# A change to a kernel

A Trainium2 kernel in raw Bass. Each change is traced through the code before it is run; then its result is given, and at the end why.

## The inputs

From the reference program:

~~~python
kernel_name = 'mk_dlrm_tower_d1_rec_r8_f6beb6'
~~~

The reference program's inputs, by name, type and shape:

~~~text
dense_ctx: float32 [2048, 16]
ids: int32 [2048, 40]
tbl_0: float32 [1250, 32]
tbl_1: float32 [1250, 32]
tbl_2: float32 [1000, 32]
tbl_3: float32 [1000, 32]
tbl_4: float32 [125000, 32]
tbl_5: float32 [125000, 32]
tbl_6: float32 [1250, 32]
tbl_7: float32 [12500, 32]
tbl_8: float32 [12500, 32]
tbl_9: float32 [125000, 32]
tbl_10: float32 [1000, 32]
tbl_11: float32 [1000, 32]
tbl_12: float32 [125000, 32]
tbl_13: float32 [1250, 32]
tbl_14: float32 [1000, 32]
tbl_15: float32 [1250, 32]
tbl_16: float32 [12500, 32]
tbl_17: float32 [1000, 32]
tbl_18: float32 [1250, 32]
tbl_19: float32 [1000, 32]
tbl_20: float32 [12500, 32]
tbl_21: float32 [1000, 32]
tbl_22: float32 [12500, 32]
tbl_23: float32 [1250, 32]
tbl_24: float32 [1000, 32]
tbl_25: float32 [12500, 32]
tbl_26: float32 [12500, 32]
tbl_27: float32 [1000, 32]
tbl_28: float32 [125000, 32]
tbl_29: float32 [12500, 32]
tbl_30: float32 [1000, 32]
tbl_31: float32 [1000, 32]
tbl_32: float32 [12500, 32]
tbl_33: float32 [12500, 32]
tbl_34: float32 [1000, 32]
tbl_35: float32 [1000, 32]
tbl_36: float32 [1250, 32]
tbl_37: float32 [125000, 32]
tbl_38: float32 [12500, 32]
tbl_39: float32 [12500, 32]
W_top1: float32 [32, 512]
b_top1: float32 [512]
W_top2: float32 [512, 256]
b_top2: float32 [256]
W_top3: float32 [256, 1]
L0_rec_W: float32 [780, 32, 32]
L0_rec_dense_w: float32 [780, 16]
L0_rec_dense_b: float32 [16]
L0_rec_gamma: float32 [16]
L0_rec_beta: float32 [16]
~~~

## The kernel

This version passes the check below.

~~~python
import concourse.bass as bass
from concourse import mybir
from contextlib import ExitStack
F32 = mybir.dt.float32
F32R = mybir.dt.float32r
I32 = mybir.dt.int32
ALU = mybir.AluOpType
ACT = mybir.ActivationFunctionType
P = 128
FIELDS = 40
E = 32
GROUP = 4
GROUPS = FIELDS // GROUP
D = 16
QUADS = 4
LN_EPS = 1e-3
BS = 256
BT = BS // P
TILES = [(g, w) for g in range(GROUPS) for w in range(g + 1)]
NT = len(TILES)
TILE_MOVERS = [range(GROUP * g + (w == g), GROUP * (g + 1)) for g, w in TILES]
RING = 5
assert NT % RING == 0
TILES_BEFORE = [g * (g + 1) // 2 for g in range(GROUPS + 1)]
UNITS_IN = [len(movers) for movers in TILE_MOVERS]
UNITS_BEFORE = [sum(UNITS_IN[:i]) for i in range(NT + 1)]
UNITS = UNITS_BEFORE[NT]
PIECES = 21
PIECE = UNITS // PIECES * P
assert UNITS % PIECES == 0
CONTRACT_LAG = 3
SPLIT_AFTER = {49: 0, 51: 1, 53: 2, 2: 3, 6: 4, 11: 5, 16: 6, 22: 7, 30: 8, 39: 9}
FRONT_AFTER = {51: 0, 53: 1, 0: 2, 4: 3, 8: 4, 13: 5, 18: 6, 24: 7, 32: 8, 41: 9}
PIECES_BEFORE = (8, 7, 6)
assert len(PIECES_BEFORE) == sum(g < TILES[i][0] for i, g in SPLIT_AFTER.items())
assert sum(PIECES_BEFORE) == PIECES
FRONTS_FIRST = sum(g < TILES[i][0] for i, g in FRONT_AFTER.items())
HIGH_FIRST = 3
COPY_H_AFTER = CONTRACT_LAG - 1
MLP_AFTER = {6: "center", 10: "variance", 17: "up_0", 19: "up_1", 21: "up_2", 23: "up_3"}
MLP_AFTER.update({26 + 2 * c: f"middle_{c}" for c in range(8)})
MLP_AFTER[44] = "out"
MLP_NORM_AFTER = 13
STORED_AFTER = 50
MLP_STAGES = len(MLP_AFTER)
XS_RING = 2
MOVERS_RING = 4
def interaction_tower(nc, ids, tables, w_units, dw, dense_b, gamma, beta, ctx_t,
                      w1, b1, w2, b2, w3, out):
    B = ids.shape[0]
    BLOCKS = B // BS
    H1, H2 = w2.shape
    M1, M2 = H1 // P, H2 // P
    C = w1.shape[0]
    assert BLOCKS >= 4 and BLOCKS % 2 == 0 and M1 == 4 and M2 == 2
    with ExitStack() as ctx:
        def sb(name, shape, dt=F32):
            return ctx.enter_context(nc.sbuf_tensor(name, shape, dt))
        def sem(name):
            return ctx.enter_context(nc.semaphore(name))
        w_split = sb("w_split", [P, UNITS * P], F32R)
        dw_sb = sb("dw_sb", [P, UNITS, D])
        windows = sb("windows", [P, 2, GROUPS, BS])
        movers = sb("movers", [P, MOVERS_RING, GROUP, BS], F32R)
        x_nat = sb("x_nat", [P, GROUPS, BT, GROUP * E])
        x_split = sb("x_split", [P, XS_RING, BT, GROUP, 2, E], F32R)
        products = sb("products", [P, RING, GROUP, BS])
        ids_sb = sb("ids_sb", [P, 2, BT, FIELDS], I32)
        identity = sb("identity", [P, P])
        identity_r = sb("identity_r", [P, P], F32R)
        centering = sb("centering", [P, D])
        averaging = sb("averaging", [D, D])
        db_sb, gamma_sb, beta_sb = sb("db_sb", [P, 1]), sb("gamma_sb", [D, 1]), sb("beta_sb", [D, 1])
        w1_sb = sb("w1_sb", [C, H1])
        w2_sb = sb("w2_sb", [P, M1, H2])
        w3_sb = sb("w3_sb", [P, M2])
        b1_sb, b2_sb = sb("b1_sb", [P, M1]), sb("b2_sb", [P, M2])
        h_sb = sb("h_sb", [P, BS])
        sq_sb, std_sb = sb("sq_sb", [D, BS]), sb("std_sb", [D, BS])
        rstd_sb = sq_sb
        eps_sb = sb("eps_sb", [D, 1])
        z_cat = sb("z_cat", [C, 2, BS])
        a1 = sb("a1", [P, M1, BS])
        a2 = a1[:, 0:M2, :]
        y_sb = sb("y_sb", [1, BS])
        flats = [windows[0:64, 1, :, :].rearrange("p u b -> p (u b)"),
                 products[0:64, :, :, :].rearrange("p r u b -> p (r u b)")]
        staging = [flat[:, s * PIECE:(s + 1) * PIECE]
                   for flat, size in zip(flats, (GROUPS * BS, RING * GROUP * BS))
                   for s in range(size // PIECE)]
        STAGES = len(staging)
        t_ps = ctx.enter_context(nc.psum_tensor("t_ps", [P, 2, GROUP, BS], F32))
        mover_ps = ctx.enter_context(nc.psum_tensor("mover_ps", [P, 2, BS], F32))
        window_ps = ctx.enter_context(nc.psum_tensor("window_ps", [P, 2 * BS], F32))
        h_ps = ctx.enter_context(nc.psum_tensor("h_ps", [P, 2 * BS], F32))
        mlp_ps = ctx.enter_context(nc.psum_tensor("mlp_ps", [P, 2, BS], F32))
        weights_in = [sem(f"weights_in{s}") for s in range(len(staging))]
        dense_in = sem("dense_in")
        params_in = sem("params_in")
        ids_in = [sem(f"ids_in{s}") for s in range(2)]
        context_in = [sem(f"context_in{s}") for s in range(2)]
        gathered = [sem(f"gathered{g}") for g in range(GROUPS)]
        high_weights = sem("high_weights")
        low_weights = sem("low_weights")
        constants = sem("constants")
        identity_rounded = sem("identity_rounded")
        high_split = sem("high_split")
        low_split = sem("low_split")
        h_cleared = sem("h_cleared")
        movers_transposed = sem("movers_transposed")
        windows_transposed = sem("windows_transposed")
        movers_ready = sem("movers_ready")
        windows_ready = sem("windows_ready")
        t_ready = sem("t_ready")
        multiplied = sem("multiplied")
        contracted = sem("contracted")
        h_copied = sem("h_copied")
        mlp_mm = sem("mlp_mm")
        mlp_act = sem("mlp_act")
        normed = sem("normed")
        out_done = sem("out_done")
        block = ctx.enter_context(nc.Block())
        class Step:
            def __init__(self, k, half, parity, first=False, last=False):
                self.k, self.half, self.parity, self.first, self.last = k, half, parity, first, last
            def before(self):
                return Step(self.k - 1, self.half - (1 - self.parity), 1 - self.parity)
            def after(self):
                return Step(self.k + 1, self.half + self.parity, 1 - self.parity)
        def each_block(engine, emit):
            emit(Step(0, 0, 0, first=True))
            with engine.Fori(0, BLOCKS // 2 - 1) as i:
                emit(Step(2 * i + 1, i, 1))
                emit(Step(2 * i + 2, i + 1, 0))
            emit(Step(BLOCKS - 1, BLOCKS // 2 - 1, 1, last=True))
        def for_next(i, g):
            return g < TILES[i][0]
        def movers_slot(b, g):
            return (GROUPS * b.parity + g) % MOVERS_RING
        def t_slot(b, i):
            return (NT * b.parity + i) % 2
        def pieces_before(g):
            return range(sum(PIECES_BEFORE[:g]), sum(PIECES_BEFORE[:g + 1]))
        ACT_STEPS = 8
        NORM_STEPS = 3
        @block.sync
        def _(sp):
            for piece in range(PIECES):
                s = piece % STAGES
                if piece >= STAGES:
                    sp.wait_ge(high_weights, piece - STAGES + 1)
                    sp.wait_ge(low_weights, piece - STAGES + 1)
                for copy in range(2):
                    sp.dma_start(staging[s][copy * E:(copy + 1) * E, :],
                                 w_units[:, piece * PIECE:(piece + 1) * PIECE]).then_inc(weights_in[s], 16)
                if piece == STAGES - 1:
                    for s in range(GROUP):
                        sp.dma_start(dw_sb[s * E:(s + 1) * E, :, :],
                                     dw[s:s + 1, :, :].broadcast_to([E, UNITS, D])).then_inc(dense_in, 16)
            sp.wait_ge(h_cleared, 2)
            for dst, src in ((db_sb, dense_b), (gamma_sb, gamma), (beta_sb, beta)):
                sp.dma_start(dst[0:D, :], src.rearrange("(d o) -> d o", o=1)).then_inc(params_in, 16)
            sp.dma_start(w1_sb[:, :], w1).then_inc(params_in, 16)
            sp.dma_start(w2_sb[:, :, :], w2.rearrange("(m p) n -> p m n", p=P)).then_inc(params_in, 16)
            sp.dma_start(w3_sb[:, :], w3).then_inc(params_in, 16)
            sp.dma_start(b1_sb[:, :], b1).then_inc(params_in, 16)
            sp.dma_start(b2_sb[:, :], b2).then_inc(params_in, 16)
        @block.gpsimd
        def _(pool):
            pool.memset(identity[:], 0.0).then_inc(constants, 1)
            pool.memset(centering[:], -1.0 / D).then_inc(constants, 1)
            pool.memset(averaging[:], 1.0 / D).then_inc(constants, 1)
            pool.memset(eps_sb[:], LN_EPS).then_inc(constants, 1)
            to_be_read = [pool.alloc_register(f"to_be_read{s}") for s in range(2)]
            pool.reg_mov(to_be_read[0], 1)
            def finish_constants():
                pool.wait_ge(constants, 4)
                pool.affine_select(out=identity[:], in_=identity[:], compare_op=ALU.not_equal, fill=1.0,
                                   base=0, pattern=[[-1, P]], channel_multiplier=1).then_inc(constants, 1)
                for q in range(QUADS):
                    pool.affine_select(out=centering[:], in_=centering[:], compare_op=ALU.not_equal,
                                       fill=1.0 - 1.0 / D, base=-32 * q, pattern=[[-1, D]],
                                       channel_multiplier=1).then_inc(constants, 1)
                    pool.wait_ge(constants, 6 + q)
            def gather(b, g):
                if g == 0:
                    pool.wait_ge(ids_in[b.parity], 16 * (b.half + 1))
                if not b.first:
                    count = GROUPS * (b.k - 1) + g + 1 if b.last else to_be_read[g % 2]
                    pool.wait_ge(low_split, count)
                    pool.wait_ge(windows_transposed, count)
                    if not b.last:
                        pool.reg_add(to_be_read[(g + 1) % 2], to_be_read[g % 2], 1)
                for t in range(BT):
                    for f in range(GROUP):
                        field = GROUP * g + f
                        pool.indirect_dma_start(
                            x_nat[:, g, t, f * E:(f + 1) * E], None, tables[field][:, :],
                            bass.IndirectOffsetOnAxis(ap=ids_sb[:, b.parity, t, field:field + 1], axis=0)
                        ).then_inc(gathered[g], 16)
            def emit(b):
                for g in range(GROUPS):
                    gather(b, g)
                    if b.first and g == 0:
                        finish_constants()
            each_block(pool, emit)
        @block.scalar
        def _(act):
            def load_ids(b):
                act.dma_start(ids_sb[:, b.parity, :, :],
                              ids[bass.ds(b.k * BS, BS), :].rearrange("(t p) f -> p t f", p=P)
                              ).then_inc(ids_in[b.parity], 16)
            def load_context(b):
                act.dma_start(z_cat[D:C, b.parity, :], ctx_t[:, bass.ds(b.k * BS, BS)]
                              ).then_inc(context_in[b.parity], 16)
            load_ids(Step(0, 0, 0))
            def split_high(b, g):
                act.wait_ge(gathered[g], BT * GROUP * 16 * (b.k + 1))
                if not b.first or g >= XS_RING:
                    act.wait_ge(movers_transposed, GROUPS * b.k + g - XS_RING + 1)
                xs = x_split[:, g % XS_RING, :, :, :, :]
                act.activation(xs[:, :, :, 0, :],
                               x_nat[:, g, :, :].rearrange("p t (f e) -> p t f e", e=E),
                               ACT.Copy).then_inc(high_split, 1)
            def evacuate(b, g):
                seq = GROUPS * b.k + g
                act.wait_ge(movers_transposed, seq + 1)
                if not b.first or g >= MOVERS_RING:
                    behind = b if g >= MOVERS_RING else b.before()
                    act.wait_ge(t_ready, NT * behind.k + TILES_BEFORE[(g - MOVERS_RING) % GROUPS + 1])
                slot = movers[:, movers_slot(b, g), :, :].rearrange("p (a c) b -> p a c b", c=2)
                for odd in range(2):
                    for half in range(2):
                        last = act.activation(slot[half * 64:(half + 1) * 64, :, odd, :],
                                              mover_ps[odd * 64:(odd + 1) * 64, :, :], ACT.Copy)
                last.then_inc(movers_ready, 1)
                act.wait_ge(windows_transposed, seq + 1)
                if g == 0 and not b.first:
                    act.wait_ge(multiplied, NT * (b.k - 1) + 1)
                act.activation(windows[:, b.parity, g, :], window_ps[:, 0:BS], ACT.Copy).then_inc(windows_ready, 1)
            def mlp(b, stage):
                stage_no = list(MLP_AFTER.values()).index(stage)
                act.wait_ge(mlp_mm, MLP_STAGES * b.k + stage_no + 1)
                done = ACT_STEPS * b.k
                if stage == "center":
                    act.activation(sq_sb[:, :], mlp_ps[0:D, 0, :], ACT.Square).then_inc(mlp_act, 1)
                elif stage == "variance":
                    act.activation(std_sb[:, :], mlp_ps[0:D, 1, :], ACT.Sqrt, bias=eps_sb[:, :]
                                   ).then_inc(mlp_act, 1)
                elif stage in ("up_1", "up_3"):
                    for m in range(2):
                        c = int(stage[-1]) - 1 + m
                        act.activation(a1[:, c, :], mlp_ps[:, m, :], ACT.Relu, bias=b1_sb[:, c:c + 1]
                                       ).then_inc(mlp_act, 1)
                elif stage == "middle_7":
                    for m in range(2):
                        last = act.activation(a2[:, m, :], mlp_ps[:, m, :], ACT.Relu,
                                              bias=b2_sb[:, m:m + 1])
                    last.then_inc(mlp_act, 1)
                elif stage == "out":
                    act.activation(y_sb[:, :], mlp_ps[0:1, 0, :], ACT.Copy).then_inc(mlp_act, 1)
                    act.wait_ge(mlp_act, done + ACT_STEPS)
                    act.dma_start(out[bass.ds(b.k * BS, BS), :].rearrange("b o -> o b"), y_sb[:, :]
                                  ).then_inc(out_done, 16)
            def copy_h(b):
                act.wait_ge(params_in, 8 * 16)
                act.wait_ge(contracted, NT * (b.k + 1))
                act.activation(h_sb[:, :], h_ps[:, 0:BS], ACT.Identity,
                               bias=db_sb[:, :]).then_inc(h_copied, 1)
            def split_weights_high(pieces):
                for piece in pieces:
                    s = piece % STAGES
                    act.wait_ge(weights_in[s], 32 * (piece // STAGES + 1))
                    act.activation(w_split[0:64, piece * PIECE:(piece + 1) * PIECE], staging[s], ACT.Copy
                                   ).then_inc(high_weights, 1)
            split_weights_high(pieces_before(0))
            act.wait_ge(constants, 9)
            act.activation(identity_r[:, :], identity[:, :], ACT.Copy).then_inc(identity_rounded, 1)
            for g in range(len(PIECES_BEFORE)):
                split_high(Step(0, 0, 0, first=True), g)
                split_weights_high(pieces_before(g + 1)[:HIGH_FIRST])
                if g < FRONTS_FIRST:
                    evacuate(Step(0, 0, 0, first=True), g)
                split_weights_high(pieces_before(g + 1)[HIGH_FIRST:])
            def emit(b):
                if not b.last:
                    load_ids(b.after())
                load_context(b)
                for i in range(NT):
                    if i == COPY_H_AFTER and not b.first:
                        copy_h(b.before())
                    if i in MLP_AFTER and not b.first:
                        mlp(b.before(), MLP_AFTER[i])
                    if i == STORED_AFTER and not b.first:
                        act.wait_ge(out_done, 16 * b.k)
                    for events, do in ((FRONT_AFTER, evacuate), (SPLIT_AFTER, split_high)):
                        if i in events and not (b.last and for_next(i, events[i])):
                            do(b.after() if for_next(i, events[i]) else b, events[i])
            each_block(act, emit)
            final = Step(BLOCKS - 1, BLOCKS // 2 - 1, 1)
            copy_h(final)
            for stage in MLP_AFTER.values():
                mlp(final, stage)
            act.wait_ge(out_done, 16 * BLOCKS)
        @block.vector
        def _(dve):
            dve.memset(h_ps[:, :], 0.0).then_inc(h_cleared, 1)
            dve.memset(db_sb[:, :], 0.0).then_inc(h_cleared, 1)
            def split_low(b, g):
                dve.wait_ge(high_split, GROUPS * b.k + g + 1)
                dve.wait_ge(gathered[g], BT * GROUP * 16 * (b.k + 1))
                xs = x_split[:, g % XS_RING, :, :, :, :]
                dve.tensor_tensor(xs[:, :, :, 1, :], x_nat[:, g, :, :].rearrange("p t (f e) -> p t f e", e=E),
                                  xs[:, :, :, 0, :].bitcast(F32), ALU.subtract).then_inc(low_split, 1)
            def split_weights_low(pieces):
                for piece in pieces:
                    s = piece % STAGES
                    dve.wait_ge(weights_in[s], 32 * (piece // STAGES + 1))
                    dve.wait_ge(high_weights, piece + 1)
                    at = slice(piece * PIECE, (piece + 1) * PIECE)
                    dve.tensor_tensor(w_split[64:P, at], staging[s], w_split[0:64, at].bitcast(F32),
                                      ALU.subtract).then_inc(low_weights, 1)
            def multiply(b, i):
                n = NT * b.k + i
                g, w = TILES[i]
                dve.wait_ge(t_ready, n + 1)
                if w == 0:
                    dve.wait_ge(windows_ready, GROUPS * b.k + g + 1)
                if not b.first or i >= RING:
                    dve.wait_ge(contracted, n + 1 - RING)
                count = UNITS_IN[i]
                window = windows[:, b.parity, w, :].unsqueeze(1).broadcast_to([P, count, BS])
                dve.tensor_tensor(products[:, i % RING, 0:count, :], t_ps[:, t_slot(b, i), 0:count, :],
                                  window, ALU.mult).then_inc(multiplied, 1)
            def norm(b):
                dve.wait_ge(params_in, 8 * 16)
                dve.wait_ge(mlp_act, ACT_STEPS * b.k + 2)
                dve.reciprocal(rstd_sb[:, :], std_sb[:, :]).then_inc(normed, 1)
                dve.wait_ge(normed, NORM_STEPS * b.k + 1)
                dve.tensor_tensor(rstd_sb[:, :], mlp_ps[0:D, 0, :], rstd_sb[:, :], ALU.mult).then_inc(normed, 1)
                dve.wait_ge(normed, NORM_STEPS * b.k + 2)
                dve.tensor_scalar(z_cat[0:D, b.parity, :], rstd_sb[:, :], gamma_sb[:, :], beta_sb[:, :],
                                  ALU.mult, ALU.add).then_inc(normed, 1)
            for g in range(len(PIECES_BEFORE)):
                split_weights_low(pieces_before(g))
                split_low(Step(0, 0, 0, first=True), g)
            def emit(b):
                for i in range(NT):
                    multiply(b, i)
                    if i == MLP_NORM_AFTER and not b.first:
                        norm(b.before())
                    if i in SPLIT_AFTER and not (b.last and for_next(i, SPLIT_AFTER[i])):
                        split_low(b.after() if for_next(i, SPLIT_AFTER[i]) else b, SPLIT_AFTER[i])
            each_block(dve, emit)
            norm(Step(BLOCKS - 1, BLOCKS // 2 - 1, 1))
        @block.tensor
        def _(pe):
            def transpose_group(b, g):
                seq = GROUPS * b.k + g
                pe.wait_ge(low_split, seq + 1)
                if not b.first or g >= 1:
                    pe.wait_ge(movers_ready, seq)
                for pair in range(2):
                    for t in range(BT):
                        last = pe.matmul(
                            mover_ps[:, pair, t * P:(t + 1) * P],
                            x_split[:, g % XS_RING, t, 2 * pair:2 * pair + 2, :, :].rearrange("p f h e -> p (f h e)"),
                            identity_r[:, :], start=True, stop=True)
                last.then_inc(movers_transposed, 1)
                if not b.first or g >= 1:
                    pe.wait_ge(windows_ready, seq)
                pe.wait_ge(gathered[g], BT * GROUP * 16 * (b.k + 1))
                for t in range(BT):
                    last = pe.transpose(window_ps[:, t * P:(t + 1) * P], x_nat[:, g, t, :], identity[:, :])
                last.then_inc(windows_transposed, 1)
            def interact(b, i):
                n = NT * b.k + i
                g, w = TILES[i]
                if w == 0:
                    pe.wait_ge(movers_ready, GROUPS * b.k + g + 1)
                if not b.first or n >= 2:
                    pe.wait_ge(multiplied, n - 1)
                for at, j in enumerate(TILE_MOVERS[i]):
                    u = UNITS_BEFORE[i] + at
                    last = pe.matmul(t_ps[:, t_slot(b, i), at, :], w_split[:, u * P:(u + 1) * P],
                                     movers[:, movers_slot(b, g), j % GROUP, :], start=True, stop=True)
                last.then_inc(t_ready, 1)
            def contract(b, i):
                pe.wait_ge(multiplied, NT * b.k + i + 1)
                if i == 0 and not b.first:
                    pe.wait_ge(h_copied, b.k)
                for at in range(UNITS_IN[i]):
                    u = UNITS_BEFORE[i] + at
                    q = u % QUADS
                    last = pe.matmul(h_ps[32 * q:32 * q + D, 0:BS], dw_sb[:, u, :], products[:, i % RING, at, :],
                                     start=(u < QUADS), stop=(u >= UNITS - QUADS))
                last.then_inc(contracted, 1)
            def mlp_waits(b, stage):
                done = ACT_STEPS * b.k
                if stage == "center":
                    pe.wait_ge(params_in, 8 * 16)
                    pe.wait_ge(h_copied, b.k + 1)
                elif stage == "variance":
                    pe.wait_ge(mlp_act, done + 1)
            def mlp(b, stage):
                done = ACT_STEPS * b.k
                if stage == "center":
                    last = pe.matmul(mlp_ps[0:D, 0, :], centering[:, :], h_sb[:, :], start=True, stop=True)
                elif stage == "variance":
                    last = pe.matmul(mlp_ps[0:D, 1, :], averaging[:, :], sq_sb[:, :], start=True, stop=True)
                elif stage.startswith("up"):
                    c = int(stage[-1])
                    if c == 0:
                        pe.wait_ge(normed, NORM_STEPS * (b.k + 1))
                        pe.wait_ge(context_in[b.parity], 16 * (b.half + 1))
                    elif c == 2:
                        pe.wait_ge(mlp_act, done + 4)
                    last = pe.matmul(mlp_ps[:, c % 2, :], w1_sb[:, c * P:(c + 1) * P], z_cat[:, b.parity, :],
                                     start=True, stop=True)
                elif stage != "out":
                    m, c = divmod(int(stage[-1]), M1)
                    if m == 0 and c == 0:
                        pe.wait_ge(mlp_act, done + 6)
                    last = pe.matmul(mlp_ps[:, m, :], w2_sb[:, c, m * P:(m + 1) * P], a1[:, c, :],
                                     start=(c == 0), stop=(c == M1 - 1))
                else:
                    pe.wait_ge(mlp_act, done + 7)
                    for c in range(M2):
                        last = pe.matmul(mlp_ps[0:1, 0, :], w3_sb[:, c:c + 1], a2[:, c, :],
                                         start=(c == 0), stop=(c == M2 - 1))
                last.then_inc(mlp_mm, 1)
            pe.wait_ge(constants, 9)
            pe.wait_ge(identity_rounded, 1)
            for g in range(FRONTS_FIRST):
                transpose_group(Step(0, 0, 0, first=True), g)
            pe.wait_ge(low_weights, PIECES)
            pe.wait_ge(high_weights, PIECES)
            pe.wait_ge(dense_in, 16 * GROUP)
            pe.wait_ge(h_cleared, 1)
            def emit(b):
                for i in range(NT):
                    stage = None if b.first else MLP_AFTER.get(i)
                    if stage:
                        mlp_waits(b.before(), stage)
                    if i >= CONTRACT_LAG:
                        contract(b, i - CONTRACT_LAG)
                    elif not b.first:
                        contract(b.before(), NT + i - CONTRACT_LAG)
                    if stage:
                        mlp(b.before(), stage)
                    interact(b, i)
                    if i in FRONT_AFTER and not (b.last and for_next(i, FRONT_AFTER[i])):
                        transpose_group(b.after() if for_next(i, FRONT_AFTER[i]) else b, FRONT_AFTER[i])
            each_block(pe, emit)
            final = Step(BLOCKS - 1, BLOCKS // 2 - 1, 1)
            for i in range(NT - CONTRACT_LAG, NT):
                contract(final, i)
            for stage in MLP_AFTER.values():
                mlp_waits(final, stage)
                mlp(final, stage)
def layouts(w, dense_w):
    import numpy as np
    pair = {}
    for i in range(FIELDS):
        for j in range(i + 1, FIELDS):
            pair[i, j] = len(pair)
    w_units = np.zeros((E, UNITS, P), w.dtype)
    dw = np.zeros((GROUP, UNITS, D), dense_w.dtype)
    order = [(j, w) for (g, w), movers in zip(TILES, TILE_MOVERS) for j in movers]
    for u, (j, window) in enumerate(order):
        for s in range(GROUP):
            i = GROUP * window + s
            if i < j:
                w_units[:, u, s * E:(s + 1) * E] = w[pair[i, j]].T
                dw[s, u] = dense_w[pair[i, j]]
    return w_units.reshape(E, UNITS * P), dw
def by_partition(v):
    import numpy as np
    return np.asarray(v).reshape(-1, P).T
def kernel(**inputs):
    import numpy as np
    import concourse.bacc as bacc
    from concourse.bass_utils import run_bass_kernel_spmd
    w_units, dw = layouts(np.asarray(inputs["L0_rec_W"]), np.asarray(inputs["L0_rec_dense_w"]))
    arrays = {"ids": inputs["ids"]}
    for f in range(FIELDS):
        arrays[f"tbl_{f}"] = inputs[f"tbl_{f}"]
    arrays.update(
        w_units=w_units, dw=dw,
        dense_b=inputs["L0_rec_dense_b"], gamma=inputs["L0_rec_gamma"], beta=inputs["L0_rec_beta"],
        ctx_t=np.asarray(inputs["dense_ctx"]).T, w1=inputs["W_top1"], b1=by_partition(inputs["b_top1"]),
        w2=inputs["W_top2"], b2=by_partition(inputs["b_top2"]), w3=by_partition(inputs["W_top3"]))
    arrays = {name: np.ascontiguousarray(a) for name, a in arrays.items()}
    nc = bacc.Bacc("TRN2", target_bir_lowering=False, num_devices=1)
    aps = {name: nc.dram_tensor(f"in_{name}", a.shape, mybir.dt.from_np(a.dtype), kind="ExternalInput").ap()
           for name, a in arrays.items()}
    out = nc.dram_tensor("out", (arrays["ids"].shape[0], 1), F32, kind="ExternalOutput").ap()
    tables = [aps.pop(f"tbl_{f}") for f in range(FIELDS)]
    interaction_tower(nc, tables=tables, out=out, **aps)
    result = run_bass_kernel_spmd(nc, [{f"in_{name}": a for name, a in arrays.items()}], core_ids=[0])
    return result.results[0]["out"]
~~~

## The check

Each version is built for the chip and then run in the instruction-level simulator with its race detector on. The run must end, and the outputs must be finite and agree with the reference within bounds. A version can fail by a data race, a semaphore race, a deadlock, NaN or inf, wrong values, a read of memory that it has not written, or a refusal by the build. The simulator fills memory that was never written with NaN and refuses most reads of bytes that still belong to an earlier tile. The race detector takes semaphore waits and drains, with what follows from them, as order. Queue order serves between TensorE's matmuls and transposes, except in the row-tile case below; on another engine it does not order a compute instruction's write after an earlier compute instruction's read, whatever the distance. It also counts as data races, when nothing orders them, two engines on one PSUM bank and 32-partition quadrant, reads included; two matmuls from different row tiles of one tiling mode into one bank and quadrant; and two Pool instructions in which different Q7 cores both read or both write the same 16 partitions, the cores being counted from each operand's start partition. A wait on an engine's compute instruction covers its earlier compute instructions. Most reads of SBUF or PSUM bytes last written under another tensor's name are refused, padding included.

## Change 1, to the kernel above

~~~diff
--- before.py
+++ after.py
@@ -13,6 +13,7 @@
 GROUPS = FIELDS // GROUP
 D = 16
 QUADS = 4
+QUAD = 32
 LN_EPS = 1e-3
 BS = 256
 BT = BS // P
@@ -68,17 +69,17 @@
         ids_sb = sb("ids_sb", [P, 2, BT, FIELDS], I32)
         identity = sb("identity", [P, P])
         identity_r = sb("identity_r", [P, P], F32R)
-        centering = sb("centering", [P, D])
-        averaging = sb("averaging", [D, D])
-        db_sb, gamma_sb, beta_sb = sb("db_sb", [P, 1]), sb("gamma_sb", [D, 1]), sb("beta_sb", [D, 1])
+        centering = sb("centering", [P, QUAD])
+        averaging = sb("averaging", [P, P])
+        db_sb, gamma_sb, beta_sb = sb("db_sb", [P, 1]), sb("gamma_sb", [P, 1]), sb("beta_sb", [P, 1])
         w1_sb = sb("w1_sb", [C, H1])
         w2_sb = sb("w2_sb", [P, M1, H2])
         w3_sb = sb("w3_sb", [P, M2])
         b1_sb, b2_sb = sb("b1_sb", [P, M1]), sb("b2_sb", [P, M2])
         h_sb = sb("h_sb", [P, BS])
-        sq_sb, std_sb = sb("sq_sb", [D, BS]), sb("std_sb", [D, BS])
+        sq_sb, std_sb = sb("sq_sb", [P, BS // QUADS]), sb("std_sb", [P, BS // QUADS])
         rstd_sb = sq_sb
-        eps_sb = sb("eps_sb", [D, 1])
+        eps_sb = sb("eps_sb", [P, 1])
         z_cat = sb("z_cat", [C, 2, BS])
         a1 = sb("a1", [P, M1, BS])
         a2 = a1[:, 0:M2, :]
@@ -135,6 +136,8 @@
             emit(Step(BLOCKS - 1, BLOCKS // 2 - 1, 1, last=True))
         def for_next(i, g):
             return g < TILES[i][0]
+        def up_bank(c):
+            return t_ps[:, c // 2, 2 * (c % 2), :]
         def movers_slot(b, g):
             return (GROUPS * b.parity + g) % MOVERS_RING
         def t_slot(b, i):
@@ -142,6 +145,8 @@
         def pieces_before(g):
             return range(sum(PIECES_BEFORE[:g]), sum(PIECES_BEFORE[:g + 1]))
         ACT_STEPS = 8
+        CONSTANTS = 5 + 2 * QUADS
+        PARAMS = 14
         NORM_STEPS = 3
         @block.sync
         def _(sp):
@@ -158,8 +163,10 @@
                         sp.dma_start(dw_sb[s * E:(s + 1) * E, :, :],
                                      dw[s:s + 1, :, :].broadcast_to([E, UNITS, D])).then_inc(dense_in, 16)
             sp.wait_ge(h_cleared, 2)
-            for dst, src in ((db_sb, dense_b), (gamma_sb, gamma), (beta_sb, beta)):
-                sp.dma_start(dst[0:D, :], src.rearrange("(d o) -> d o", o=1)).then_inc(params_in, 16)
+            for dst, src, quads in ((db_sb, dense_b, 1), (gamma_sb, gamma, QUADS), (beta_sb, beta, QUADS)):
+                for q in range(quads):
+                    sp.dma_start(dst[QUAD * q:QUAD * q + D, :], src.rearrange("(d o) -> d o", o=1)
+                                 ).then_inc(params_in, 16)
             sp.dma_start(w1_sb[:, :], w1).then_inc(params_in, 16)
             sp.dma_start(w2_sb[:, :, :], w2.rearrange("(m p) n -> p m n", p=P)).then_inc(params_in, 16)
             sp.dma_start(w3_sb[:, :], w3).then_inc(params_in, 16)
@@ -169,7 +176,7 @@
         def _(pool):
             pool.memset(identity[:], 0.0).then_inc(constants, 1)
             pool.memset(centering[:], -1.0 / D).then_inc(constants, 1)
-            pool.memset(averaging[:], 1.0 / D).then_inc(constants, 1)
+            pool.memset(averaging[:], 0.0).then_inc(constants, 1)
             pool.memset(eps_sb[:], LN_EPS).then_inc(constants, 1)
             to_be_read = [pool.alloc_register(f"to_be_read{s}") for s in range(2)]
             pool.reg_mov(to_be_read[0], 1)
@@ -178,10 +185,13 @@
                 pool.affine_select(out=identity[:], in_=identity[:], compare_op=ALU.not_equal, fill=1.0,
                                    base=0, pattern=[[-1, P]], channel_multiplier=1).then_inc(constants, 1)
                 for q in range(QUADS):
+                    pool.wait_ge(constants, 5 + 2 * q)
+                    pool.memset(averaging[QUAD * q:QUAD * q + D, QUAD * q:QUAD * (q + 1)], 1.0 / D
+                                ).then_inc(constants, 1)
+                    pool.wait_ge(constants, 6 + 2 * q)
                     pool.affine_select(out=centering[:], in_=centering[:], compare_op=ALU.not_equal,
-                                       fill=1.0 - 1.0 / D, base=-32 * q, pattern=[[-1, D]],
+                                       fill=1.0 - 1.0 / D, base=-QUAD * q, pattern=[[-1, QUAD]],
                                        channel_multiplier=1).then_inc(constants, 1)
-                    pool.wait_ge(constants, 6 + q)
             def gather(b, g):
                 if g == 0:
                     pool.wait_ge(ids_in[b.parity], 16 * (b.half + 1))
@@ -238,14 +248,18 @@
                 if g == 0 and not b.first:
                     act.wait_ge(multiplied, NT * (b.k - 1) + 1)
                 act.activation(windows[:, b.parity, g, :], window_ps[:, 0:BS], ACT.Copy).then_inc(windows_ready, 1)
-            def mlp(b, stage):
+            def mlp(b, stage, final=False):
                 stage_no = list(MLP_AFTER.values()).index(stage)
                 act.wait_ge(mlp_mm, MLP_STAGES * b.k + stage_no + 1)
                 done = ACT_STEPS * b.k
                 if stage == "center":
-                    act.activation(sq_sb[:, :], mlp_ps[0:D, 0, :], ACT.Square).then_inc(mlp_act, 1)
+                    act.activation(sq_sb[:, :], mlp_ps[:, 0, 0:BS // QUADS], ACT.Square).then_inc(mlp_act, 1)
                 elif stage == "variance":
-                    act.activation(std_sb[:, :], mlp_ps[0:D, 1, :], ACT.Sqrt, bias=eps_sb[:, :]
+                    act.activation(std_sb[:, :], mlp_ps[:, 1, 0:BS // QUADS], ACT.Sqrt, bias=eps_sb[:, :]
+                                   ).then_inc(mlp_act, 1)
+                elif stage.startswith("up") and final:
+                    c = int(stage[-1])
+                    act.activation(a1[:, c, :], up_bank(c), ACT.Relu, bias=b1_sb[:, c:c + 1]
                                    ).then_inc(mlp_act, 1)
                 elif stage in ("up_1", "up_3"):
                     for m in range(2):
@@ -263,7 +277,7 @@
                     act.dma_start(out[bass.ds(b.k * BS, BS), :].rearrange("b o -> o b"), y_sb[:, :]
                                   ).then_inc(out_done, 16)
             def copy_h(b):
-                act.wait_ge(params_in, 8 * 16)
+                act.wait_ge(params_in, PARAMS * 16)
                 act.wait_ge(contracted, NT * (b.k + 1))
                 act.activation(h_sb[:, :], h_ps[:, 0:BS], ACT.Identity,
                                bias=db_sb[:, :]).then_inc(h_copied, 1)
@@ -274,7 +288,7 @@
                     act.activation(w_split[0:64, piece * PIECE:(piece + 1) * PIECE], staging[s], ACT.Copy
                                    ).then_inc(high_weights, 1)
             split_weights_high(pieces_before(0))
-            act.wait_ge(constants, 9)
+            act.wait_ge(constants, CONSTANTS)
             act.activation(identity_r[:, :], identity[:, :], ACT.Copy).then_inc(identity_rounded, 1)
             for g in range(len(PIECES_BEFORE)):
                 split_high(Step(0, 0, 0, first=True), g)
@@ -300,7 +314,7 @@
             final = Step(BLOCKS - 1, BLOCKS // 2 - 1, 1)
             copy_h(final)
             for stage in MLP_AFTER.values():
-                mlp(final, stage)
+                mlp(final, stage, final=True)
             act.wait_ge(out_done, 16 * BLOCKS)
         @block.vector
         def _(dve):
@@ -333,17 +347,19 @@
                 dve.tensor_tensor(products[:, i % RING, 0:count, :], t_ps[:, t_slot(b, i), 0:count, :],
                                   window, ALU.mult).then_inc(multiplied, 1)
             def norm(b):
-                dve.wait_ge(params_in, 8 * 16)
+                dve.wait_ge(params_in, PARAMS * 16)
                 dve.wait_ge(mlp_act, ACT_STEPS * b.k + 2)
                 dve.reciprocal(rstd_sb[:, :], std_sb[:, :]).then_inc(normed, 1)
                 dve.wait_ge(normed, NORM_STEPS * b.k + 1)
-                dve.tensor_tensor(rstd_sb[:, :], mlp_ps[0:D, 0, :], rstd_sb[:, :], ALU.mult).then_inc(normed, 1)
+                dve.tensor_tensor(rstd_sb[:, :], mlp_ps[:, 0, 0:BS // QUADS], rstd_sb[:, :],
+                                  ALU.mult).then_inc(normed, 1)
                 dve.wait_ge(normed, NORM_STEPS * b.k + 2)
-                dve.tensor_scalar(z_cat[0:D, b.parity, :], rstd_sb[:, :], gamma_sb[:, :], beta_sb[:, :],
-                                  ALU.mult, ALU.add).then_inc(normed, 1)
-            for g in range(len(PIECES_BEFORE)):
-                split_weights_low(pieces_before(g))
-                split_low(Step(0, 0, 0, first=True), g)
+                for q in range(QUADS):
+                    rows = slice(QUAD * q, QUAD * q + D)
+                    last = dve.tensor_scalar(z_cat[0:D, b.parity, q * BS // QUADS:(q + 1) * BS // QUADS],
+                                             rstd_sb[rows, :], gamma_sb[rows, :], beta_sb[rows, :],
+                                             ALU.mult, ALU.add)
+                last.then_inc(normed, 1)
             def emit(b):
                 for i in range(NT):
                     multiply(b, i)
@@ -392,35 +408,35 @@
                 for at in range(UNITS_IN[i]):
                     u = UNITS_BEFORE[i] + at
                     q = u % QUADS
-                    last = pe.matmul(h_ps[32 * q:32 * q + D, 0:BS], dw_sb[:, u, :], products[:, i % RING, at, :],
+                    last = pe.matmul(h_ps[QUAD * q:QUAD * q + D, 0:BS], dw_sb[:, u, :], products[:, i % RING, at, :],
                                      start=(u < QUADS), stop=(u >= UNITS - QUADS))
                 last.then_inc(contracted, 1)
-            def mlp_waits(b, stage):
+            def mlp(b, stage, final=False):
                 done = ACT_STEPS * b.k
                 if stage == "center":
-                    pe.wait_ge(params_in, 8 * 16)
+                    pe.wait_ge(params_in, PARAMS * 16)
                     pe.wait_ge(h_copied, b.k + 1)
+                    for q in range(QUADS):
+                        last = pe.matmul(mlp_ps[QUAD * q:QUAD * (q + 1), 0, 0:BS // QUADS], centering[:, :],
+                                         h_sb[:, q * BS // QUADS:(q + 1) * BS // QUADS],
+                                         start=True, stop=True)
                 elif stage == "variance":
                     pe.wait_ge(mlp_act, done + 1)
-            def mlp(b, stage):
-                done = ACT_STEPS * b.k
-                if stage == "center":
-                    last = pe.matmul(mlp_ps[0:D, 0, :], centering[:, :], h_sb[:, :], start=True, stop=True)
-                elif stage == "variance":
-                    last = pe.matmul(mlp_ps[0:D, 1, :], averaging[:, :], sq_sb[:, :], start=True, stop=True)
+                    last = pe.matmul(mlp_ps[:, 1, 0:BS // QUADS], averaging[:, :], sq_sb[:, :],
+                                     start=True, stop=True)
                 elif stage.startswith("up"):
                     c = int(stage[-1])
                     if c == 0:
                         pe.wait_ge(normed, NORM_STEPS * (b.k + 1))
                         pe.wait_ge(context_in[b.parity], 16 * (b.half + 1))
-                    elif c == 2:
+                    elif c == 2 and not final:
                         pe.wait_ge(mlp_act, done + 4)
-                    last = pe.matmul(mlp_ps[:, c % 2, :], w1_sb[:, c * P:(c + 1) * P], z_cat[:, b.parity, :],
+                    last = pe.matmul(up_bank(c) if final else mlp_ps[:, c % 2, :], w1_sb[:, c * P:(c + 1) * P], z_cat[:, b.parity, :],
                                      start=True, stop=True)
                 elif stage != "out":
                     m, c = divmod(int(stage[-1]), M1)
-                    if m == 0 and c == 0:
-                        pe.wait_ge(mlp_act, done + 6)
+                    if m == 0 and (c == 0 or final):
+                        pe.wait_ge(mlp_act, done + (3 + c if final else 6))
                     last = pe.matmul(mlp_ps[:, m, :], w2_sb[:, c, m * P:(m + 1) * P], a1[:, c, :],
                                      start=(c == 0), stop=(c == M1 - 1))
                 else:
@@ -429,7 +445,7 @@
                         last = pe.matmul(mlp_ps[0:1, 0, :], w3_sb[:, c:c + 1], a2[:, c, :],
                                          start=(c == 0), stop=(c == M2 - 1))
                 last.then_inc(mlp_mm, 1)
-            pe.wait_ge(constants, 9)
+            pe.wait_ge(constants, CONSTANTS)
             pe.wait_ge(identity_rounded, 1)
             for g in range(FRONTS_FIRST):
                 transpose_group(Step(0, 0, 0, first=True), g)
@@ -441,13 +457,11 @@
                 for i in range(NT):
                     stage = None if b.first else MLP_AFTER.get(i)
                     if stage:
-                        mlp_waits(b.before(), stage)
+                        mlp(b.before(), stage)
                     if i >= CONTRACT_LAG:
                         contract(b, i - CONTRACT_LAG)
                     elif not b.first:
                         contract(b.before(), NT + i - CONTRACT_LAG)
-                    if stage:
-                        mlp(b.before(), stage)
                     interact(b, i)
                     if i in FRONT_AFTER and not (b.last and for_next(i, FRONT_AFTER[i])):
                         transpose_group(b.after() if for_next(i, FRONT_AFTER[i]) else b, FRONT_AFTER[i])
@@ -456,8 +470,7 @@
             for i in range(NT - CONTRACT_LAG, NT):
                 contract(final, i)
             for stage in MLP_AFTER.values():
-                mlp_waits(final, stage)
-                mlp(final, stage)
+                mlp(final, stage, final=True)
 def layouts(w, dense_w):
     import numpy as np
     pair = {}
~~~

### Trace

1. Hunks in the diff's order.
 - A `QUAD = 32` constant is added.
 - `centering` becomes [P, 32] and `averaging` [P, P]. `gamma_sb`, `beta_sb` and `eps_sb` become [P, 1]; `sq_sb` and `std_sb` become [P, 64].
 - `up_bank(c)` is added, a view of `t_ps`. `CONSTANTS` and `PARAMS` replace the literals 9 and 8.
 - SP: gamma and beta are loaded once per quadrant (`params_in`).
 - Pool: `averaging` is zeroed, then four memsets are interleaved with the `centering` selects (`constants`).
 - ACT: `mlp` takes `final`, and center and variance work on 128 partitions by 64 columns.
 - DVE: `norm` works on 128 partitions and writes `z_cat` by four instructions. The three lines after `norm` that loop over `PIECES_BEFORE` are deleted.
 - PE: `mlp_waits` is folded into `mlp`, the call moves ahead of `contract`, and the final block's up stages go to `up_bank`.

2. Do the constants reach their new count? Four memsets give 4 and the identity select gives 5. Each quadrant adds 2, so the total is 13, and `CONSTANTS = 5 + 2 * QUADS` is 13. For q=1, `pool.wait_ge(constants, 7)` precedes the memset of `averaging[32:48, 32:64]` and `wait_ge(constants, 8)` precedes the select. Each wait covers every earlier Pool increment, so the sub-range memset is ordered after the whole-tensor zero memset even though its start partition shifts the cores. This one closes.

3. Parameter count: 1 for `db_sb`, 4 for gamma, 4 for beta, then w1, w2, w3, b1, b2, which makes 14 = `PARAMS`. Gamma rows 32q to 32q+15 are written, and `norm` reads only `rows = slice(QUAD * q, QUAD * q + D)`, so no unwritten row is read.

4. Layer-norm values. `centering` holds -1/16 everywhere, with 15/16 where p - 32q equals the column. Rows 16 to 31 of each quadrant of `h_sb` are zero because `h_ps` and `db_sb` were cleared. Output column d is therefore h minus the mean for d < 16, and minus the mean for d ≥ 16. `averaging` has ones over 16 only on rows 32q to 32q+15, so the variance ignores the extra lanes, and all 128 lanes stay finite under the Sqrt and reciprocal. The output at partition 32q is 32 columns wide and starts on a quadrant, which the Trainium skill's TensorE page requires of a column tile. The operands are legal.

5. Final-block banks. `t_ps` is [P, 2, 4, 256] fp32, 8 KiB a partition, or four banks. `up_bank(0..3)` takes units 0 and 2 of each slot, one bank apiece. The last `contract` waits `multiplied` up to NT*BLOCKS, so DVE has finished reading `t_ps`. ACT increments are center 1, variance 2, then up_0 to up_3 giving 3 to 6; `3 + c` matches them.

6. Now the deletion on DVE. The removed lines are `for g in range(len(PIECES_BEFORE)):`, `split_weights_low(pieces_before(g))` and `split_low(Step(0, 0, 0, first=True), g)`. Is `split_weights_low` called elsewhere? The function definition stays, and no other line of the kernel calls it. Its body holds the only `.then_inc(low_weights, 1)`. So `low_weights` stays at 0 for the whole run.

7. Who waits on `low_weights`? UNITS is 4*55 - 10 = 210, so PIECE is 10 units, 1280 columns. STAGES is 2560/1280 + 5120/1280 = 2 + 4 = 6. On SP, pieces 0 to 5 are loaded freely. Piece 6 meets `sp.wait_ge(low_weights, piece - STAGES + 1)`, which is 1. It never passes, so SP stops there, after the `dense_in` loads of piece 5.

8. ACT: `split_weights_high(pieces_before(0))` covers pieces 0 to 7. Piece 6 has s=0 and waits `weights_in[0]` for 32*2 = 64. The semaphore holds 32 from piece 0's two copies. ACT stops after `high_weights` = 6, before `identity_rounded` is incremented.

9. PE: `pe.wait_ge(constants, 13)` passes, then `pe.wait_ge(identity_rounded, 1)` waits on ACT for ever. Even past it, `transpose_group` of block 0, group 0 waits `low_split` for 1.

10. Does `low_split` have another source before that? `emit` on DVE calls `split_low` only from `SPLIT_AFTER`. In block 0, groups 0 to 2 sit at i = 49, 51, 53, which by `for_next` belong to the next block; group 3 comes at i=2. So groups 0, 1 and 2 of block 0 are never split on DVE. The first `multiply(b, 0)` waits `t_ready` for 1, which PE must supply. DVE stops right after the two `h_cleared` memsets.

11. Pool: block 0 gathers need only `ids_in`, so all ten groups are issued. In block 1, `pool.wait_ge(low_split, count)` with count 1 stops it. All five queues are now blocked, with no DMA left in flight that could release one.

12. Could anything be refused or race earlier? What runs before the stall is weight loads to separate staging slices, the four `dw_sb` loads to separate partitions, ACT's load of block 0's `ids_sb`, which Pool waits for, gathers to separate `x_nat` slices, the ordered Pool constants, ACT's copies of pieces 0 to 5 after their full 32, and two DVE memsets to distinct tensors. Moving `mlp` ahead of `contract` adds no early access, since it starts in block 1. The new engine operands of steps 2 to 5 looked legal, so the build has no seen reason to refuse.

13. Weighing: the stall is certain on every schedule, since a semaphore with waits at SP and PE has lost its sole increment. The layer-norm rework is sound on the lines traced but is never reached. The forecast is a deadlock in the start-up phase.

Verdict before the run: it deadlocks (chance of passing: 2 in 100).

### Result

The version deadlocked.

~~~text
DeadlockException: Deadlock detected!
simulate(): machine quiescent with 17 timeline(s) still parked — deadlock:
  core 0 I-1253: parked on SemWait { wait: SyncWait { sync_type: semaphore, id: 100, ant_name: Some("weights_in0"), wait_mode: sem_ge_imm, wait_value: Some(64), wait_reg: None }, receive_overhead_ns: 8 }
  core 0 I-2072: parked on SemWait { wait: SyncWait { sync_type: semaphore, id: 133, ant_name: Some("t_ready"), wait_mode: sem_ge_imm, wait_value: Some(1), wait_reg: None }, receive_overhead_ns: 11 }
  core 0 I-3256: parked on SemWait { wait: SyncWait { sync_type: semaphore, id: 125, ant_name: Some("identity_rounded"), wait_mode: sem_ge_imm, wait_value: Some(1), wait_reg: None }, receive_overhead_ns: 12 }
[cut]
~~~

## Trying a fix

Step 6 found this fault: the deleted start-up loop on DVE held the sole call of `split_weights_low`. The message matches: `weights_in0` parked at 64 is step 8, `identity_rounded` at 1 is step 9, and `t_ready` at 1 is step 10. The rest is cut.

~~~diff
--- before.py
+++ after.py
@@ -361,4 +361,7 @@
                                              ALU.mult, ALU.add)
                 last.then_inc(normed, 1)
+            for g in range(len(PIECES_BEFORE)):
+                split_weights_low(pieces_before(g))
+                split_low(Step(0, 0, 0, first=True), g)
             def emit(b):
                 for i in range(NT):
~~~

The loop again supplies 21 `low_weights` and the first three `low_split` increments, so SP, ACT, PE and Pool can leave start-up. The new risk is code never reached before: the quadrant layer norm, `mlp` ahead of `contract`, and `up_bank`. Their waits need only multiplies and contracts issued earlier, the ACT count still totals 8 a block, and the four up outputs lie in separate banks. A pass is therefore expected. Chance of passing: 93 in 100.

The patched version passed the check.

The run confirms that the patch cures the fault: the restored increments let start-up finish. No chip ran the patched version. Nothing the change set out to do is given up, and `low_weights` has no other printed source to mend. The forecast's "Their waits need only multiplies and contracts issued earlier" is false: `mlp` also waits on `params_in`, `h_copied`, `mlp_act`, `normed` and `context_in`. The run passed with those waits in place.

## Why change 1 failed

The rule comes from the code: a `wait_ge` passes only if some instruction raises its semaphore to the count. Before the change, the DVE loop ahead of `each_block(dve, emit)` supplied all 21 `low_weights` increments and the `low_split` increments of groups 0 to 2 of block 0. A chip should hang as well; the Trainium skill's page on debugging hangs lists unsatisfiable semaphore waits as a cause of kernel hangs (not run).

The trace in hindsight. The forecast before the first run was right. Steps 6 to 10 decided it.

Step 11 is false: "`pool.wait_ge(low_split, count)` with count 1 stops it". In block 1, group 0, `gather` first runs `pool.wait_ge(ids_in[b.parity], 16 * (b.half + 1))`, which is `ids_in1` at 16. That load is `load_ids(b.after())` in ACT's `emit`, which ACT never reaches. Pool stops one wait earlier, and the deadlock is unchanged.

The first run does not test the layer-norm rework of step 4 or the final-block banks of step 5, because the stall comes first. The patched version, which restores only the deleted loop, passed the check with both in place.

To carry over. When a change removes or moves code that increments a semaphore, check for each wait on that semaphore that enough increments remain to reach its count, and that none of them can run only after that wait has passed.
